# Sign convolution residual block, normalisation, then frequency-domain mixing of spectral filters

A Trainium2 kernel in raw Bass, and a series of changes to it. Each change is traced through the code, then its result is given.

The kernel runs four stages in turn: `prepare`, `norm_and_convolve`, `mix_frequencies` and `finish`, which pass data through DRAM scratch tensors. In `norm_and_convolve`, each of 16 image pairs is centered by a matmul, turned into signs for a nine-tap convolution in seven chunks, normalised, and added to the scaled convolution plus its input to give `x1_t`. In `mix_frequencies`, 32 units pass through a ring of seven PSUM banks that the tensor engine fills, and the scalar and vector engines empty by position parity; inverse chunks lag two units behind. `finish` transforms back and adds the stored `x1`. Every engine follows its own instruction stream, and counting semaphores raised on the producing instructions order the sharing of buffers and banks between engines.

## The inputs

The reference program's inputs, by name, type and shape:

~~~text
x: float32 [32, 64, 56, 56]
L0_conv_weight: float32 [64, 64, 3, 3]
L0_conv_gamma: float32 [64]
L0_conv_beta: float32 [64]
L0_conv_bn_mean: float32 [64]
L0_conv_bn_var: float32 [64]
L0_ffn_sigma: float32 [16]
L0_ffn_phi: float32 [2048, 16]
L0_ffn_M_u: float32 [4, 3, 64, 64]
L0_ffn_M_phi_plus: float32 [4, 16, 64, 64]
L0_ffn_M_phi_minus: float32 [4, 16, 64, 64]
L0_ffn_log_weights: float32 [4]
L0_ffn_gumbel: float32 [4]
~~~

## The kernel

This version passes the check below. Parts that the changes do not touch are left out, as marked.

~~~python
from contextlib import ExitStack
import numpy as np
import concourse.bass as bass
from concourse import mybir
F32 = mybir.dt.float32
BF16 = mybir.dt.bfloat16
F16 = mybir.dt.float16
I32 = mybir.dt.int32
ALU = mybir.AluOpType
ACT = mybir.ActivationFunctionType
AX = mybir.AxisListType.X
NIMG, CH, HGT, WID = 32, 64, 56, 56
TOK = HGT * WID
NBR = 4
KF, KU = 16, 3
PHI_LEN = 2048
NFFT = 4096
NA = 32
NB = TOK // NA
NSLOT = 64
NALPHA = 32
NROW = 2 * NSLOT
NUNIT = NSLOT // 2
NF = 2 * NALPHA
NK = 2 * KF + KU
KI = 64
KROWS = KI + NK
KS = 3 * NK
NPAIR = NIMG // 2
PREFETCHED = (0, 1, NPAIR - 2, NPAIR - 1)
ZCOLS = NIMG * CH + KS
CROWS = 8
NCONV = HGT // CROWS
CW = CROWS * WID
ACH = 4
NTOK = NA // ACH
HALF = NTOK // 2
TW = ACH * 2 * CH
MASKG = 8
NMASK = NA // MASKG
ROWS_A = (NBR - 1) * NK
ROWS_B = NK
M_COLS = CH * CH
M_PIECES = ((0, 0, ROWS_A, 0), (1, 0, ROWS_B, ROWS_A), (1, KI, ROWS_B, ROWS_A))
HALF_TOP = 14
EXPONENT = 0x7F800000
RSQRT_MAGIC = 0x5F3759DF
NEWTON = 3
# ... lines 49 to 52 left out
def constants():
# ... lines 54 to 97 left out
    eye = np.tile(np.eye(NK), (NBR, 1))
    select = np.tile(eye, (1, 3))
# ... lines 100 to 111 left out
def rsqrt_steps(nc, link, y, v, t0, t1):
    rsqrt_guess(nc, link, y, v, t0)
    rsqrt_newton(nc, link, y, v, t0, t1)
# ... lines 115 to 125 left out
RSQRT_STEPS = 2 + 3 * NEWTON
REFINE_STEPS = 4 * NEWTON
def two_by_two(eng, count, body, last_apart=0):
    body(0, 0, 1)
    body(1, 1, 1)
    with eng.Fori(1, (count - last_apart) // 2) as h:
        body(2 * h, 0, h + 1)
        body(2 * h + 1, 1, h + 1)
    for n in range(count - last_apart, count):
        body(n, n % 2, n // 2 + 1)
def known(n, *values):
    return isinstance(n, int) and n in values
def after_wait(eng, sem):
    eng.sem_inc(sem, 1)
def is_first(n):
    return known(n, 0)
def prepare(nc, d, keep):
    with ExitStack() as own:
        def sb(name, shape, dt=F32):
            return own.enter_context(nc.sbuf_tensor(name, shape, dt))
        def sem(name):
            return own.enter_context(nc.semaphore(name))
# ... lines 148 to 164 left out
        p_w = own.enter_context(nc.psum_tensor("p_w", [128, 4, 512], F32))
        p_f = own.enter_context(nc.psum_tensor("p_f", [128, 4, 512], F32))
# ... lines 167 to 173 left out
        def _(sp):
# ... lines 175 to 178 left out
            for h in range(2):
                half = slice(CH * h, CH * h + CH)
                sp.dma_start(w_raw[half, :], d["weight"].rearrange("o i h w -> o (i h w)")).then_inc(loaded["conv"], 16)
                for n, name in enumerate(("gamma", "beta", "bn_mean", "bn_var")):
                    sp.dma_start(bn[half, n:n + 1], d[name].rearrange("(o a) -> o a", a=1)).then_inc(loaded["bn"], 16)
            sp.dma_start(keep["ident"][:], d["c_ident"]).then_inc(loaded["const"], 16)
            sp.dma_start(keep["center"][:], d["c_center"]).then_inc(loaded["const"], 16)
            sp.dma_start(mix[:, 0:4], d["log_weights"].partition_broadcast(128)).then_inc(loaded["mix"], 16)
            sp.dma_start(mix[:, 4:8], d["gumbel"].partition_broadcast(128)).then_inc(loaded["mix"], 16)
            sp.dma_start(keep["low"][:], d["c_low"]).then_inc(loaded["sel"], 16)
            sp.dma_start(s2[:], d["c_step_last"]).then_inc(loaded["mask"], 16)
# ... lines 190 to 195 left out
            for q in range(2):
                sp.dma_start(keep["x_in"][q][:], x_pairs[q]).then_inc(keep["x_loaded"][q], 16)
            sp.wait_ge(filt_saved, 4)
            sp.dma_start(d["z"][:, :, NIMG * CH:ZCOLS], filt_z[:].rearrange("p a n k -> p a (n k)")).then_inc(filt_stored, 16)
            for row, n, src in ((0, KF, d["M_plus"]), (KF, KF, d["M_minus"]), (2 * KF, KU, d["M_u"])):
                for i in range(NBR):
# ... lines 202 to 209 left out
        @block.gpsimd
        def _(pool):
            nc.gpsimd.memset(sig[:, 1, :], 0.25).then_inc(zeroed, 1)
            pool.wait_ge(zeroed, 1)
            pool.wait_ge(loaded["phi"], 48)
            nc.gpsimd.tensor_tensor(sig[:, 2, :], sig[:, 0, :], sig[:, 1, :], ALU.pow).then_inc(pow_done, 1)
            nc.gpsimd.memset(keep["pad"][:], 0.0)
            nc.gpsimd.memset(keep["peaks"][:], 0.0).then_inc(zeroed, 1)
        @block.scalar
        def _(act):
            act.wait_ge(loaded["conv"], 32)
            act.wait_ge(step, 1)
            for h in range(2):
                half = slice(CH * h, CH * h + CH)
                nc.scalar.activation(w_diag[half, :, half], w_raw[half, :].rearrange("o (i t) -> o t i", t=9),
                                     ACT.Sign).then_inc(signed, 1)
            act.wait_ge(exp_in, 1)
            nc.scalar.activation(mix[:, 12:16], mix[:, 12:16], ACT.Exp).then_inc(exp_done, 1)
        @block.tensor
        def _(pe):
            pe.wait_ge(loaded["step1"], 16)
            pe.wait_ge(filt_ready, 1)
            for c in range(4):
                nc.tensor.matmul(p_f[:, c, 0:8 * NK], s1[0:KI, :], filt[:, 8 * c:8 * c + 8, :],
                                 start=True, stop=True).then_inc(filt_dft, 1)
            pe.wait_ge(loaded["const"], 32)
            pe.wait_ge(signed, 2)
            for t in range(9):
                mm = nc.tensor.transpose(p_w[:, t // 4, 128 * (t % 4):128 * (t % 4) + 128], w_diag[:, t, :],
                                         keep["ident"][:])
            mm.then_inc(turned, 1)
        @block.vector
        def _(dve):
            n = [0]
            def link(ins):
                n[0] += 1
                ins.then_inc(step, 1)
                dve.wait_ge(step, n[0])
# ... lines 248 to 256 left out
            link(nc.vector.tensor_reduce(keep["peaks"][0:KI, 2:3], filt[:, :, 0:KF], mybir.AxisListType.XY,
                                         ALU.max, apply_absolute_value=True))
            nc.vector.memset(bn[:, 15:16], 0.0).then_inc(filt_ready, 1)
            dve.wait_ge(loaded["bn"], 128)
            dve.wait_ge(loaded["conv"], 32)
            link(nc.vector.tensor_reduce(bn[:, 4:5], w_raw[:], AX, ALU.add, apply_absolute_value=True))
# ... lines 263 to 275 left out
            link(nc.vector.tensor_copy(keep["conv_w"][:].rearrange("p t o -> p (t o)"),
                                       p_w[:, 0:3, :].rearrange("p a b -> p (a b)")[:, 0:9 * 128]))
            dve.wait_ge(loaded["mix"], 32)
            link(nc.vector.tensor_tensor(mix[:, 8:12], mix[:, 0:4], mix[:, 4:8], ALU.add))
            link(nc.vector.tensor_reduce(mix[:, 16:17], mix[:, 8:12], AX, ALU.max))
            nc.vector.tensor_scalar(mix[:, 12:16], mix[:, 8:12], mix[:, 16:17], None, ALU.subtract).then_inc(exp_in, 1)
            dve.wait_ge(exp_done, 1)
            link(nc.vector.tensor_reduce(mix[:, 17:18], mix[:, 12:16], AX, ALU.add))
# ... lines 284 to 317 left out
def norm_and_convolve(nc, d, keep):
    with ExitStack() as own:
        def sb(name, shape, dt=F32):
            return own.enter_context(nc.sbuf_tensor(name, shape, dt))
        def sem(name):
            return own.enter_context(nc.semaphore(name))
# ... lines 324 to 335 left out
        p_cen = own.enter_context(nc.psum_tensor("p_cen", [128, 2, 512], F32))
        p_conv = own.enter_context(nc.psum_tensor("p_conv", [128, 2, 512], F32))
        p_xt = own.enter_context(nc.psum_tensor("p_xt", [128, 2, 512], F32))
        p_rt = own.enter_context(nc.psum_tensor("p_rt", [128, 2, 512], F32))
        peaks_done, row_peak_done = sem("peaks_done"), sem("row_peak_done")
        (cen_ready, cen_saved, conv_ready, xt_ready, rt_ready, z_ready, sign_done, xt_copied, xt_squared, z_saved,
         y_saved, r_done, sq2_done, sq2_done_late, u_done, ssq1_done, x1_done, u_centered, u_centered_late,
         mean2_done, ssq2_done, guess2_step, rstd2_step, x1_stored, step) = (
            sem(n) for n in (
                "cen_ready", "cen_saved", "conv_ready", "xt_ready", "rt_ready", "z_ready", "sign_done", "xt_copied",
                "xt_squared", "z_saved", "y_saved", "r_done", "sq2_done", "sq2_done_late", "u_done", "ssq1_done",
                "x1_done", "u_centered", "u_centered_late", "mean2_done", "ssq2_done", "guess2_step", "rstd2_step",
                "x1_stored", "norm_step"))
        sp_turn = sem("sp_turn")
        x_pairs = d["x"].rearrange("(q i) c h w -> q (i c) (h w)", i=2)
        block = own.enter_context(nc.Block())
        @block.sync
        def _(sp):
            def load(q, slot):
                sp.dma_start(x_in[slot][:], x_pairs[q]).then_inc(x_loaded[slot], 16)
            def store_z(q):
                sp.wait_ge(z_saved, NTOK * q + 2 * NTOK)
                after_wait(sp, sp_turn)
                sp.dma_start(d["z"][:, :, bass.ds(q * 128, 128)],
                             z_sb[:].rearrange("p c (a n) -> p (c a) n", n=128)).then_inc(z_stored, 16)
            def body(q, slot, use):
                if not known(q, 0, 1):
                    store_z(q - 2)
                sp.wait_ge(x1_done, NTOK * q + NTOK)
                after_wait(sp, sp_turn)
                sp.dma_start(d["x1"][q], x1_t[:].rearrange("p c n -> p (c n)")).then_inc(x1_stored, 16)
                if not known(q, NPAIR - 2, NPAIR - 1):
                    sp.wait_ge(xt_ready, NTOK * q + NTOK)
                    after_wait(sp, sp_turn)
                    sp.wait_ge(r_done, NCONV * q + NCONV)
                    after_wait(sp, sp_turn)
                    load(q + 2, slot)
            sp.sem_inc(z_stored, 16)
            two_by_two(sp, NPAIR, body, last_apart=2)
            store_z(NPAIR - 2)
            store_z(NPAIR - 1)
            sp.wait_ge(x1_stored, 16 * NPAIR)
        @block.tensor
        def _(pe):
            def step1(q, slot, after, c):
                if c == 0:
                    pe.wait_ge(sign_done, NCONV * after + NCONV)
                pe.wait_ge(z_saved, NTOK * q + NTOK + max(c - 1, 0))
                if c % 2 == 0:
                    pe.wait_ge(u_done, 4 * q + c // 2 + 1)
                nc.tensor.matmul(p_cen[:, c % 2, :], keep["step1"][:, c // 2, :], u_t[slot][:, c, :],
                                 start=True, stop=True).then_inc(z_ready, 1)
            def center(q, slot, use, c):
                if c == 0:
                    pe.wait_ge(x_loaded[slot], 16 * use)
                if c >= 2:
                    pe.wait_ge(sign_done, NCONV * q + c - 1)
                elif not known(q, 0, 1, 2) and c == 0:
                    pe.wait_ge(z_saved, NTOK * q - NTOK)
                elif not is_first(q) and c == 0:
                    pe.wait_ge(sign_done, NCONV * q)
                nc.tensor.matmul(p_cen[:, c % 2, 0:CW], keep["center"][:], x_in[slot][:, CW * c:CW * c + CW],
                                 start=True, stop=True).then_inc(cen_ready, 1)
            def turn(q, c):
                if c == 0:
                    pe.wait_ge(r_done, NCONV * q + NCONV)
                if not (is_first(q) and c < 2):
                    pe.wait_ge(x1_done, NTOK * q + c - 1)
                for j in range(ACH):
                    a = ACH * c + j
                    mm = nc.tensor.transpose(p_rt[0:NB, c % 2, 128 * j:128 * j + 128], conv_y[:, a:TOK:NA],
                                             keep["ident"][:])
                mm.then_inc(rt_ready, 1)
            def body(q, slot, use):
                if is_first(q):
                    for c in range(NCONV):
                        center(0, 0, 1, c)
                pe.wait_ge(cen_saved, NCONV * q + NCONV)
                for c in range(NTOK):
                    if not (is_first(q) and c < 2):
                        pe.wait_ge(xt_copied, NTOK * q + c - 1)
                        pe.wait_ge(xt_squared, NTOK * q + c - 1)
                    for j in range(ACH):
                        a = ACH * c + j
                        mm = nc.tensor.transpose(p_xt[0:NB, c % 2, 128 * j:128 * j + 128], x_cen[:, a:TOK:NA],
                                                 keep["ident"][:])
                    mm.then_inc(xt_ready, 1)
                    if not known(q, 0, 1):
                        step1(q - 2, slot, q, c)
                for c in range(NCONV):
                    pe.wait_ge(sign_done, NCONV * q + min(c + 2, NCONV))
                    if not (is_first(q) and c < 2):
                        pe.wait_ge(y_saved, NCONV * q + c - 1)
                    for t in range(9):
                        rows = slice(CROWS * c + t // 3, CROWS * c + t // 3 + CROWS)
                        mm = nc.tensor.matmul(p_conv[:, c % 2, 0:CW], keep["conv_w"][:, t, :],
                                              pad[:, rows, t % 3:t % 3 + WID], start=(t == 0), stop=(t == 8))
                    mm.then_inc(conv_ready, 1)
                last = known(q, NPAIR - 1)
                for c in range(NTOK + 2):
                    if c < NCONV and not last:
                        center(q + 1, 1 - slot, use + slot, c)
                    if c >= 2:
                        turn(q, c - 2)
# ... lines 440 to 444 left out
        def _(act):
            def save_z(q, c):
                if c == 0:
                    act.wait_ge(z_stored, 16 * q + 16)
                act.wait_ge(z_ready, NTOK * q + c + 1)
                nc.scalar.activation(z_sb[:, c, :], p_cen[:, c % 2, :], ACT.Copy).then_inc(z_saved, 1)
            def square2(q, slot):
                act.wait_ge(u_centered, q + 1)
                if not is_first(q):
                    act.wait_ge(ssq2_done, 2 * q - 1)
                nc.scalar.activation(sq2[:, 0:HALF, :], u_t[slot][:, 0:HALF, :], ACT.Square).then_inc(sq2_done, 1)
                if known(q, NPAIR - 1):
                    act.wait_ge(u_centered_late, q + 1)
                    act.wait_ge(ssq2_done, 2 * q)
                    nc.scalar.activation(sq2[:, HALF:NTOK, :], u_t[slot][:, HALF:NTOK, :],
                                         ACT.Square).then_inc(sq2_done_late, 1)
            def signs(q):
                if not is_first(q):
                    act.wait_ge(conv_ready, NCONV * q)
                    act.wait_ge(xt_ready, NTOK * q)
                for c in range(NCONV):
                    act.wait_ge(cen_ready, NCONV * q + c + 1)
                    nc.scalar.activation(x_cen[:, CW * c:CW * c + CW], p_cen[:, c % 2, 0:CW],
                                         ACT.Copy).then_inc(cen_saved, 1)
                    nc.scalar.activation(pad[:, 1 + CROWS * c:1 + CROWS * c + CROWS, 1:1 + WID],
                                         p_cen[:, c % 2, 0:CW].rearrange("p (h w) -> p h w", w=WID),
                                         ACT.Sign).then_inc(sign_done, 1)
            def body(q, slot, use):
                if is_first(q):
                    signs(0)
                if not is_first(q):
                    act.wait_ge(x1_done, NTOK * q)
                for c in range(NTOK):
                    act.wait_ge(xt_ready, NTOK * q + c + 1)
                    nc.scalar.activation(xc_t[:, c, :], p_xt[0:NB, c % 2, :], ACT.Copy).then_inc(xt_copied, 1)
                    if not is_first(q) and c % 4 == 0:
                        act.wait_ge(ssq1_done, 2 * q + c // 4 - 1)
                    nc.scalar.activation(sq1[:, c, :], p_xt[0:NB, c % 2, :], ACT.Square).then_inc(xt_squared, 1)
                    if not known(q, 0, 1):
                        save_z(q - 2, c)
                if not is_first(q):
                    square2(q - 1, 1 - slot)
                    act.wait_ge(rt_ready, NTOK * q)
                for c in range(NCONV):
                    act.wait_ge(conv_ready, NCONV * q + c + 1)
                    nc.scalar.activation(conv_y[:, CW * c:CW * c + CW], p_conv[:, c % 2, 0:CW], ACT.Identity,
                                         bias=keep["bn"][:, 1:2], scale=keep["bn"][:, 0:1]).then_inc(y_saved, 1)
                if not known(q, NPAIR - 1):
                    signs(q + 1)
            act.sem_inc(z_saved, NTOK)
            two_by_two(act, NPAIR, body, last_apart=2)
            for c in range(NTOK):
                save_z(NPAIR - 2, c)
            square2(NPAIR - 1, (NPAIR - 1) % 2)
            for c in range(NTOK):
                save_z(NPAIR - 1, c)
        @block.gpsimd
        def _(pool):
            shape = "p c (g n) -> p (c g) n"
            def normed(q, slot):
                n = [0]
                def link(ins):
                    n[0] += 1
                    ins.then_inc(rstd2_step, 1)
                    pool.wait_ge(rstd2_step, REFINE_STEPS * q + n[0])
                pool.wait_ge(guess2_step, 4 * q + 4)
                rsqrt_refine(nc, link, st2[:, 3, :], st2[:, 6, :], st2[:, 7, :], st2[:, 5, :])
                assert n[0] == REFINE_STEPS
                for c in range(4):
                    v = u_t[slot][:, 2 * c:2 * c + 2, :].rearrange(shape, n=CH)
                    r = st2[:, 3, 16 * c:16 * c + 16].unsqueeze(2).to_broadcast([NB, 16, CH])
                    nc.gpsimd.tensor_tensor(v, v, r, ALU.mult).then_inc(u_done, 1)
            def body(q, slot, use):
                for c in range(NCONV):
                    pool.wait_ge(y_saved, NCONV * q + c + 1)
                    v = conv_y[:, CW * c:CW * c + CW]
                    nc.gpsimd.tensor_tensor(v, v, x_in[slot][:, CW * c:CW * c + CW], ALU.add).then_inc(r_done, 1)
                if not is_first(q):
                    normed(q - 1, 1 - slot)
                if known(q, NPAIR - 1):
                    return
                pool.wait_ge(mean2_done, q + 1)
                if not known(q, 0, 1):
                    pool.wait_ge(z_ready, NTOK * q - NTOK)
                nc.gpsimd.tensor_tensor(u_t[slot][:, HALF:NTOK, :].rearrange(shape, n=CH),
                                        x1_t[:, HALF:NTOK, :].rearrange(shape, n=CH),
                                        st2[:, 0, 32:64].unsqueeze(2).to_broadcast([NB, 32, CH]),
                                        ALU.subtract).then_inc(u_centered_late, 1)
                pool.wait_ge(u_centered_late, q + 1)
                if not is_first(q):
                    pool.wait_ge(ssq2_done, 2 * q)
                v = u_t[slot][:, HALF:NTOK, :]
                nc.gpsimd.tensor_tensor(sq2[:, HALF:NTOK, :], v, v, ALU.mult).then_inc(sq2_done_late, 1)
            nc.gpsimd.memset(st2[:, 7, :], 1.5)
            pool.wait_ge(peaks_done, len(M_PIECES))
            nc.gpsimd.partition_all_reduce(keep["peak"][:], keep["peaks"][:], 128, bass.bass_isa.ReduceOp.max)
            two_by_two(pool, NPAIR, body, last_apart=2)
        @block.vector
        def _(dve):
            STEPS = 1 + RSQRT_STEPS + 2 + 2
            def guess2(q):
                n = [0]
                def link(ins):
                    n[0] += 1
                    ins.then_inc(guess2_step, 1)
                    dve.wait_ge(guess2_step, 4 * q + n[0])
                for h in range(2):
                    dve.wait_ge((sq2_done, sq2_done_late)[h], q + 1)
                    nc.vector.tensor_reduce(st2[:, 1, 32 * h:32 * h + 32],
                                            sq2[:, 4 * h:4 * h + 4, :].rearrange("p c (g n) -> p (c g) n", n=CH),
                                            AX, ALU.add).then_inc(ssq2_done, 1)
                dve.wait_ge(ssq2_done, 2 * q + 2)
                if not is_first(q):
                    dve.wait_ge(u_done, 4 * q)
                link(nc.vector.tensor_scalar(st2[:, 2, :], st2[:, 1, :], 1.0 / CH, 1e-5, ALU.mult, ALU.add))
                link(nc.vector.tensor_scalar(st2[:, 6, :], st2[:, 2, :], -0.5, None, ALU.mult))
                rsqrt_guess(nc, link, st2[:, 3, :], st2[:, 2, :], st2[:, 4, :])
            def body(q, slot, use):
                first = is_first(q)
                n = [0]
                def link(ins):
                    n[0] += 1
                    ins.then_inc(step, 1)
                    dve.wait_ge(step, STEPS * q + n[0])
                for h in range(2):
                    dve.wait_ge(xt_squared, NTOK * q + 4 * h + 4)
                    nc.vector.tensor_reduce(st1[:, 0, 32 * h:32 * h + 32],
                                            sq1[:, 4 * h:4 * h + 4, :].rearrange("p c (g n) -> p (c g) n", n=CH),
                                            AX, ALU.add).then_inc(ssq1_done, 1)
                dve.wait_ge(ssq1_done, 2 * q + 2)
                link(nc.vector.tensor_scalar(st1[:, 1, :], st1[:, 0, :], 1.0 / CH, 1e-6, ALU.mult, ALU.add))
                rsqrt_steps(nc, link, st1[:, 2, :], st1[:, 1, :], st1[:, 3, :], st1[:, 4, :])
                dve.wait_ge(xt_copied, NTOK * q + NTOK)
                for h in range(2):
                    v = xc_t[:, 4 * h:4 * h + 4, :].rearrange("p c (g n) -> p (c g) n", n=CH)
                    link(nc.vector.tensor_tensor(v, v, st1[:, 2, 32 * h:32 * h + 32].unsqueeze(2)
                                                 .to_broadcast([NB, 32, CH]), ALU.mult))
                if not first:
                    guess2(q - 1)
                    dve.wait_ge(u_centered_late, q)
                if not first:
                    dve.wait_ge(x1_stored, 16 * q)
                for c in range(NTOK):
                    dve.wait_ge(rt_ready, NTOK * q + c + 1)
                    nc.vector.tensor_tensor(x1_t[:, c, :], xc_t[:, c, :], p_rt[0:NB, c % 2, :],
                                            ALU.add).then_inc(x1_done, 1)
                for h in range(2):
                    dve.wait_ge(x1_done, NTOK * q + 4 * h + 4)
                    link(nc.vector.tensor_reduce(st2[:, 0, 32 * h:32 * h + 32],
                                                 x1_t[:, 4 * h:4 * h + 4, :].rearrange("p c (g n) -> p (c g) n", n=CH),
                                                 AX, ALU.add))
                nc.vector.tensor_scalar(st2[:, 0, :], st2[:, 0, :], 1.0 / CH, None, ALU.mult).then_inc(mean2_done, 1)
                dve.wait_ge(mean2_done, q + 1)
                if not known(q, 0, 1):
                    dve.wait_ge(z_ready, NTOK * q - NTOK)
                shape = "p c (g n) -> p (c g) n"
                for h, done in ((0, u_centered), (1, u_centered_late))[0:2 if known(q, NPAIR - 1) else 1]:
                    nc.vector.tensor_tensor(u_t[slot][:, HALF * h:HALF * h + HALF, :].rearrange(shape, n=CH),
                                            x1_t[:, HALF * h:HALF * h + HALF, :].rearrange(shape, n=CH),
                                            st2[:, 0, 32 * h:32 * h + 32].unsqueeze(2).to_broadcast([NB, 32, CH]),
                                            ALU.subtract).then_inc(done, 1)
                assert n[0] == STEPS, n[0]
            dve.wait_ge(keep["m_loaded"], 16 * 3 * (NBR + 1))
# ... lines 608 to 618 left out
            def link(ins):
                n[0] += 1
                ins.then_inc(rstd2_step, 1)
                dve.wait_ge(rstd2_step, REFINE_STEPS * q + n[0])
            rsqrt_newton(nc, link, st2[:, 3, :], st2[:, 2, :], st2[:, 4, :], st2[:, 5, :])
            dve.wait_ge(u_centered_late, NPAIR)
            for c in range(4):
                v = u_t[q % 2][:, 2 * c:2 * c + 2, :].rearrange("p c (g n) -> p (c g) n", n=CH)
                r = st2[:, 3, 16 * c:16 * c + 16].unsqueeze(2).to_broadcast([NB, 16, CH])
                nc.vector.tensor_tensor(v, v, r, ALU.mult).then_inc(u_done, 1)
PLAN = [("x", 4), ("h", 16), ("inv", 4), ("mix", 4)]
LAG = 2
RING = 7
def unit_chunks():
    out = []
    for stage, count in PLAN:
        for k in range(count):
            out.append((stage, k, len(out)))
    return out
def chunk_is_there(stage, u):
    return (u >= LAG) if stage == "inv" else (u < NUNIT)
def chunks_until(u, p, engine=None):
    plan = unit_chunks()
# ... lines 642 to 653 left out
def mix_frequencies(nc, d, keep):
    chunks = unit_chunks()
    NCH = len(chunks)
    assert NCH % RING == 0 and NCH % 2 == 0
    pos = {(s, k): p for s, k, p in chunks}
    with ExitStack() as own:
        def sb(name, shape, dt=F32):
            return own.enter_context(nc.sbuf_tensor(name, shape, dt))
        def sem(name):
            return own.enter_context(nc.semaphore(name))
# ... lines 664 to 677 left out
        ring = own.enter_context(nc.psum_tensor("ring", [128, RING, 512], F32))
        p_v = own.enter_context(nc.psum_tensor("p_v", [128, 512], F32))
# ... lines 680 to 687 left out
        M_CHUNKS = CH * CH // 512
        DCH = 512 // CH
        V_PARTS = 3
        saved = [sem("saved_by_act"), sem("saved_by_dve")]
        M_SCALE, V_SCALE, UNSCALE, M_LOW, V_LOW, V_MINUS = 8, 9, 10, 12, 13, 14
# ... lines 693 to 698 left out
        def _(sp):
            def load_z(u, slot):
                sp.dma_start(z_in[slot][:], z_units[u]).then_inc(z_loaded[slot], 16)
                sp.dma_start(fwd[slot][:], d["c_fwd"][u]).then_inc(z_loaded[slot], 16)
            def body(u, slot, use):
                if not known(u, NUNIT - 2, NUNIT - 1):
                    sp.wait_ge(chunk_ready, chunks_until(u, pos["x", 3]))
                    after_wait(sp, sp_turn)
                    load_z(u + 2, slot)
                for e in range(2):
                    sp.wait_ge(saved[e], chunks_until(u, pos["mix", 3], e))
                after_wait(sp, sp_turn)
                sp.dma_start(y_in[slot], y1[slot][:]).then_inc(y_stored, 16)
                sp.wait_ge(y_stored, 16 * u + 16)
                after_wait(sp, sp_turn)
                for h in range(2):
                    sp.dma_start(yt[slot][64 * h:64 * h + 64].rearrange("p c i r e -> p c (i r e)"), y_out[slot, h]
                                 ).then_inc(yt_loaded[slot], 16)
                sp.dma_start(inv[slot][:].rearrange("p r n -> p (r n)"), d["c_inv"][u]).then_inc(yt_loaded[slot], 16)
            def load_x1(n):
                q, tile = PREFETCHED[n], keep["x1_early"][n]
                sp.dma_start(tile[0:NB].rearrange(keep["x1_shapes"][n]), d["x1"][q]).then_inc(keep["x1_early_loaded"], 16)
            sp.wait_ge(keep["z_stored"], 16 * NPAIR + 16)
            load_z(0, 0)
            load_z(1, 1)
            sp.wait_ge(m_saved, M_CHUNKS)
            for u in range(4):
                body(u, u % 2, u // 2 + 1)
            for n in range(len(PREFETCHED)):
                load_x1(n)
            with sp.Fori(2, NUNIT // 2 - 1) as h:
                body(2 * h, 0, h + 1)
                body(2 * h + 1, 1, h + 1)
            for u in (NUNIT - 2, NUNIT - 1):
                body(u, u % 2, u // 2 + 1)
        @block.gpsimd
        def _(pool):
            def store(v, slot):
                for e in range(2):
                    pool.wait_ge(saved[e], chunks_until(v + LAG, pos["inv", 3], e))
                after_wait(pool, pool_turn)
                for c in range(2):
                    for s in range(2):
                        nc.gpsimd.dma_start(w_units[v, c, s], wf[slot][64 * c:64 * c + 64, s].rearrange(
                            "p h (q i) e -> p (h q) (i e)", i=2)).then_inc(w_stored[slot], 16)
            for v in range(2):
                store(v, v)
            with pool.Fori(1, NUNIT // 2 - 1) as h:
                store(2 * h, 0)
                store(2 * h + 1, 1)
            for v in (NUNIT - 2, NUNIT - 1):
                store(v, v % 2)
            for t in range(2):
                pool.wait_ge(w_stored[t], 64 * (NUNIT // 2))
        def bank_free(eng, u, p):
            if not isinstance(u, int):
                w, at = (u, p - RING) if p >= RING else (u - 1, p - RING + NCH)
                eng.wait_ge(saved[at % 2], chunks_until(w, at, at % 2))
                return
            before = [(w, at) for w in range(u + 1) for stage, _, at in chunks
                      if chunk_is_there(stage, w) and at % RING == p % RING and (w < u or at < p)]
            if before:
                w, at = before[-1]
                eng.wait_ge(saved[at % 2], chunks_until(w, at, at % 2))
        def all_saved(eng, u, p):
            for e in range(2):
                eng.wait_ge(saved[e], chunks_until(u, p, e))
        @block.tensor
        def _(pe):
# ... lines 768 to 773 left out
            def x_chunk(u, slot, k, bank):
                for j in range(4):
                    at = CH * (8 * k + 2 * j)
                    mm = nc.tensor.matmul(bank[:, 128 * j:128 * j + 128], z_in[slot][:, at:at + 2 * CH], fwd[slot][:],
                                          start=True, stop=True)
                return mm
# ... lines 780 to 796 left out
                        mm = nc.tensor.matmul(bank[32 * j:32 * j + 32, 128 * i:128 * i + 128], xf[:, f, :],
                                              hf[:, f, :, :].rearrange("p r e -> p (r e)"),
                                              start=True, stop=True, tile_position=(0, 32 * j))
                return mm
            def inverse(u, slot, use):
                pe.wait_ge(yt_loaded[slot], 48 * (use - 1))
                for k in range(4):
                    bank_free(pe, u, pos["inv", k])
                after_wait(pe, pe_turn)
                for r in range(2):
                    for k in range(4):
                        h, s = divmod(k, 2)
                        rows = slice(32 * k, 32 * k + 32)
                        bank = ring[:, pos["inv", k] % RING, :]
                        for c in range(2):
                            mm = nc.tensor.matmul(bank[64 * c:64 * c + 64, :], inv[slot][rows, r, :],
                                                  yt[slot][rows, c, :, r, :], start=(r == 0), stop=(r == 1),
                                                  tile_position=(32 * k, 64 * c))
                        if r == 1:
                            mm.then_inc(chunk_ready, 1)
            def body(u, slot, use):
                head, tail = not (isinstance(u, int) and u >= NUNIT), not known(u, 0, 1)
                if head:
                    filters(u, slot, use)
                for stage, k, p in chunks:
                    if stage == "inv":
                        if tail and k == 0:
                            inverse(u, slot, use)
                        continue
                    if not head:
                        continue
                    bank_free(pe, u, p)
                    bank = ring[:, p % RING, :]
                    if stage == "x":
                        mm = x_chunk(u, slot, k, bank)
                    elif stage == "h":
                        mm = h_chunk(u, k, bank)
                    else:
                        mm = mix_chunk(u, k, bank)
                    mm.then_inc(chunk_ready, 1)
# ... lines 837 to 849 left out
        def m_bank(c):
            return ring[0:KS, c % RING, :].rearrange("k (d e) -> k e d", e=CH)
# ... lines 852 to 879 left out
        @block.scalar
        def _(act):
            def copy(dst, src):
                return nc.scalar.activation(dst, src, ACT.Copy)
            act.wait_ge(scaled, 1)
            for c in range(M_CHUNKS):
                act.wait_ge(m_ready, c + 1)
                nc.scalar.activation(m_high[:, c, :, :], m_bank(c), ACT.Copy, scale=sc[0:KS, M_LOW:M_LOW + 1]
                                     ).then_inc(m_rounded, 1)
            unit = saver(act, 0, copy)
            units(act, unit)
            unit(NUNIT, 0, NUNIT // 2 + 1)
            unit(NUNIT + 1, 1, NUNIT // 2 + 1)
        @block.vector
        def _(dve):
            def copy(dst, src):
                return nc.vector.tensor_copy(dst, src)
            n = [0]
            def link(ins):
                n[0] += 1
                ins.then_inc(scale_step, 1)
                dve.wait_ge(scale_step, n[0])
            def split_filters(u):
# ... lines 903 to 909 left out
                nc.vector.scalar_tensor_tensor(v_turned[:, 0, :], both[:, 1, :], minus, v_high[:, 1, :],
                                               ALU.mult, ALU.add).then_inc(v_saved, 1)
                nc.vector.scalar_tensor_tensor(v_turned[:, 1, :], both[:, 0, :], scale, v_high[:, 0, :],
                                               ALU.mult, ALU.subtract).then_inc(v_saved, 1)
# ... lines 914 to 941 left out
            def body(u, slot, use):
                if not (isinstance(u, int) and u >= NUNIT):
                    split_filters(u)
                unit(u, slot, use)
# ... lines 946 to 948 left out
def finish(nc, d, keep):
    with ExitStack() as own:
        def sb(name, shape, dt=F32):
            return own.enter_context(nc.sbuf_tensor(name, shape, dt))
        def sem(name):
            return own.enter_context(nc.semaphore(name))
# ... lines 955 to 957 left out
        p_out = own.enter_context(nc.psum_tensor("p_out", [128, 4, 512], F32))
        p_turn = own.enter_context(nc.psum_tensor("p_turn", [128, 4, 512], F32))
# ... lines 960 to 966 left out
        BANKS, LAG = 4, 2
# ... lines 968 to 974 left out
        def _(sp):
            def load_w(q, slot):
                sp.dma_start(w_in[slot][:], w_pairs[q]).then_inc(w_loaded[slot], 16)
            def load_x1(q, slot):
                sp.dma_start(x1_in[slot][:], d["x1"][q]).then_inc(x1_loaded[slot], 16)
            def body(q, slot, use):
                if known(q, NPAIR - 1):
                    return
                if not is_first(q):
                    sp.wait_ge(out_ready, NTOK * q)
                    after_wait(sp, sp_turn)
                load_w(q + 1, 1 - slot)
                if is_first(q):
                    load_x1(2, 0)
                    load_x1(3, 1)
                elif not known(q + 1, 2, 3, *PREFETCHED):
                    sp.wait_ge(turned, NTOK * q)
                    after_wait(sp, sp_turn)
                    load_x1(q + 1, 1 - slot)
            load_w(0, 0)
            for q in range(4):
                body(q, q % 2, q // 2 + 1)
            with sp.Fori(2, NPAIR // 2 - 2) as h:
                body(2 * h, 0, h + 1)
                body(2 * h + 1, 1, h + 1)
            for q in range(NPAIR - 4, NPAIR):
                body(q, q % 2, q // 2 + 1)
        @block.gpsimd
        def _(pool):
            def body(q, slot, use):
                pool.wait_ge(out_saved, NTOK * q + NTOK)
                after_wait(pool, pool_turn)
                nc.gpsimd.dma_start(out_pairs[q], out_sb[slot][:].rearrange("p b a -> p (b a)")
                                    ).then_inc(out_stored[slot], 16)
            two_by_two(pool, NPAIR, body)
            for s in range(2):
                pool.wait_ge(out_stored[s], 16 * (NPAIR // 2))
        @block.tensor
        def _(pe):
# ... lines 1014 to 1030 left out
            def body(q, slot, use):
                for c in range(NTOK):
                    last_step(q, slot, use, c)
                    if c >= LAG:
                        turn(q, slot, c - LAG)
                    elif not is_first(q):
                        turn(q - 1, 1 - slot, NTOK + c - LAG)
# ... lines 1038 to 1047 left out
        def _(dve):
            def body(q, slot, use):
                if known(q, *PREFETCHED):
                    dve.wait_ge(keep["x1_early_loaded"], 16 * len(PREFETCHED))
                else:
                    dve.wait_ge(x1_loaded[slot], 16 * (use - 1))
                total = x1_of(q, slot)
                for c in range(NTOK):
                    dve.wait_ge(out_ready, NTOK * q + c + 1)
                    v = total[:, 512 * c:512 * c + 512]
                    nc.vector.tensor_tensor(v, p_out[0:NB, c % BANKS, :], v, ALU.add).then_inc(summed, 1)
            two_by_two(dve, NPAIR, body, last_apart=2)
        @block.scalar
        def _(act):
            def body(q, slot, use):
                if not known(q, 0, 1):
                    act.wait_ge(out_stored[slot], 16 * (use - 1))
                for c in range(NTOK):
                    act.wait_ge(turned, NTOK * q + c + 1)
                    nc.scalar.activation(out_sb[slot][:, :, ACH * c:ACH * c + ACH],
                                         p_turn[:, c % BANKS, 0:ACH * NB].rearrange("p (a b) -> p b a", b=NB),
                                         ACT.Copy).then_inc(out_saved, 1)
            two_by_two(act, NPAIR, body)
def build(nc, d):
    d["z"] = nc.dram_tensor("z_scratch", [NROW, NA, ZCOLS], F32).ap()
    d["w"] = nc.dram_tensor("w_scratch", [NPAIR, NROW, NA, 128], F32).ap()
    d["y"] = nc.dram_tensor("y_scratch", [2, 16, 128, 128], F32).ap()
    d["x1"] = nc.dram_tensor("x1_scratch", [NPAIR, NB, NA * 128], F32).ap()
    with ExitStack() as ctx:
        def sb(name, shape, dt=F32):
            return ctx.enter_context(nc.sbuf_tensor(name, shape, dt))
        keep = {
# ... lines 1080 to 1091 left out
            "m_loaded": ctx.enter_context(nc.semaphore("m_loaded")),
            "z_sb": sb("z_sb", [NROW, NTOK, TW]),
            "z_stored": ctx.enter_context(nc.semaphore("z_stored")),
            "x1_early_loaded": ctx.enter_context(nc.semaphore("x1_early_loaded")),
        }
        with ExitStack() as early:
            keep["x_in"] = [early.enter_context(nc.sbuf_tensor(f"x_in{i}", [128, TOK], F32)) for i in range(2)]
            keep["x_loaded"] = [early.enter_context(nc.semaphore(f"x_loaded{i}")) for i in range(2)]
            keep["pad"] = early.enter_context(nc.sbuf_tensor("signs_padded", [128, HGT + 2, WID + 2], BF16))
# ... lines 1101 to 1106 left out
_INS = {
# ... lines 1108 to 1112 left out
def kernel(**inputs):
# ... lines 1114 to 1118 left out
    for name, a in {**given, **constants()}.items():
        arrays["in_" + name] = a
        d[name] = nc.dram_tensor("in_" + name, a.shape, mybir.dt.from_np(a.dtype), kind="ExternalInput").ap()
    d["out"] = nc.dram_tensor("out_dram", given["x"].shape, F32, kind="ExternalOutput").ap()
# ... lines 1123 to 1126 left out
~~~

## The check

Each version is built for the chip and then run in the instruction-level simulator with its race detector on. The run must end, and the outputs must be finite and agree with the reference within bounds. A version can fail by a data race (a PSUM bank conflict among them), a semaphore race, a deadlock, NaN or inf, wrong values, a read of memory that it has not written, or a refusal by the build. The simulator fills memory that was never written with NaN and refuses most reads of bytes that still belong to an earlier tile.

## Change 1, to the kernel above

~~~diff
--- before.py
+++ after.py
@@ -343,7 +343,7 @@
          mean2_done, ssq2_done, guess2_step, rstd2_step, x1_stored, step) = (
             sem(n) for n in (
                 "cen_ready", "cen_saved", "conv_ready", "xt_ready", "rt_ready", "z_ready", "sign_done", "xt_copied",
-                "xt_squared", "z_saved", "y_saved", "r_done", "sq2_done", "sq2_done_late", "u_done", "ssq1_done",
+                "xt_squared", "z_saved", "x_biased", "r_done", "sq2_done", "sq2_done_late", "u_done", "ssq1_done",
                 "x1_done", "u_centered", "u_centered_late", "mean2_done", "ssq2_done", "guess2_step", "rstd2_step",
                 "x1_stored", "norm_step"))
         sp_turn = sem("sp_turn")
@@ -425,7 +425,7 @@
                 for c in range(NCONV):
                     pe.wait_ge(sign_done, NCONV * q + min(c + 2, NCONV))
                     if not (is_first(q) and c < 2):
-                        pe.wait_ge(y_saved, NCONV * q + c - 1)
+                        pe.wait_ge(r_done, NCONV * q + c - 1)
                     for t in range(9):
                         rows = slice(CROWS * c + t // 3, CROWS * c + t // 3 + CROWS)
                         mm = nc.tensor.matmul(p_conv[:, c % 2, 0:CW], keep["conv_w"][:, t, :],
~~~

The change creates the semaphore unpacked as `y_saved` under the string "x_biased", and makes the tensor engine's convolution loop wait on `r_done` instead of `y_saved` before reusing a `p_conv` bank. Two things are to be checked: whether each `r_done` count waited for implies that the scalar engine has read that bank, and whether the gpsimd adds can reach that count while the tensor engine waits.

The scalar engine's activation for chunk `c` reads `p_conv[:, c % 2, 0:CW]` and carries `.then_inc(y_saved, 1)`. The gpsimd add for that chunk starts behind `pool.wait_ge(y_saved, NCONV * q + c + 1)` and carries `.then_inc(r_done, 1)`. An `r_done` of m takes m finished adds, so one of them is number m or higher and began after `y_saved` reached m. The wait for `NCONV * q + c - 1` thus covers chunk `c - 2`, the bank's previous user. With seven chunks, bank 0 passes from chunk 6 to the next pair's chunk 0; there `turn(q - 1, 0)`, earlier on the tensor engine, has already waited for 7q.

The adds of pair q wait only for `y_saved`. From pair 1 on the gpsimd reaches them behind `mean2_done` of q, and the turns behind that count precede this loop, as does the `step1` whose `z_ready` it also waits for; in pair 0 it waits for `peaks_done`, which the unchanged `turn(0, 0)` needs as well. Chunk 2 waits for 7q + 1, which is the add of chunk 0, whose activation waits for chunk 0's `conv_ready`, behind counts that come before this loop; each later chunk looks back two in the same way. The string is a label, and every user goes through the variable `y_saved`.

Verdict: it passes the check.

Result: the version passed the check.

## Change 2, to the kernel above

~~~diff
--- before.py
+++ after.py
@@ -339,7 +339,7 @@
         p_rt = own.enter_context(nc.psum_tensor("p_rt", [128, 2, 512], F32))
         peaks_done, row_peak_done = sem("peaks_done"), sem("row_peak_done")
         (cen_ready, cen_saved, conv_ready, xt_ready, rt_ready, z_ready, sign_done, xt_copied, xt_squared, z_saved,
-         y_saved, r_done, sq2_done, sq2_done_late, u_done, ssq1_done, x1_done, u_centered, u_centered_late,
+         x_biased, r_done, sq2_done, sq2_done_late, u_done, ssq1_done, x1_done, u_centered, u_centered_late,
          mean2_done, ssq2_done, guess2_step, rstd2_step, x1_stored, step) = (
             sem(n) for n in (
                 "cen_ready", "cen_saved", "conv_ready", "xt_ready", "rt_ready", "z_ready", "sign_done", "xt_copied",
@@ -425,7 +425,7 @@
                 for c in range(NCONV):
                     pe.wait_ge(sign_done, NCONV * q + min(c + 2, NCONV))
                     if not (is_first(q) and c < 2):
-                        pe.wait_ge(y_saved, NCONV * q + c - 1)
+                        pe.wait_ge(r_done, NCONV * q + c - 1)
                     for t in range(9):
                         rows = slice(CROWS * c + t // 3, CROWS * c + t // 3 + CROWS)
                         mm = nc.tensor.matmul(p_conv[:, c % 2, 0:CW], keep["conv_w"][:, t, :],
@@ -458,7 +458,7 @@
                     act.wait_ge(ssq2_done, 2 * q)
                     nc.scalar.activation(sq2[:, HALF:NTOK, :], u_t[slot][:, HALF:NTOK, :],
                                          ACT.Square).then_inc(sq2_done_late, 1)
-            def signs(q):
+            def signs(q, slot):
                 if not is_first(q):
                     act.wait_ge(conv_ready, NCONV * q)
                     act.wait_ge(xt_ready, NTOK * q)
@@ -469,9 +469,11 @@
                     nc.scalar.activation(pad[:, 1 + CROWS * c:1 + CROWS * c + CROWS, 1:1 + WID],
                                          p_cen[:, c % 2, 0:CW].rearrange("p (h w) -> p h w", w=WID),
                                          ACT.Sign).then_inc(sign_done, 1)
+                    v = x_in[slot][:, CW * c:CW * c + CW]
+                    nc.scalar.activation(v, v, ACT.Identity, bias=keep["bn"][:, 1:2]).then_inc(x_biased, 1)
             def body(q, slot, use):
                 if is_first(q):
-                    signs(0)
+                    signs(0, 0)
                 if not is_first(q):
                     act.wait_ge(x1_done, NTOK * q)
                 for c in range(NTOK):
@@ -484,13 +486,8 @@
                         save_z(q - 2, c)
                 if not is_first(q):
                     square2(q - 1, 1 - slot)
-                    act.wait_ge(rt_ready, NTOK * q)
-                for c in range(NCONV):
-                    act.wait_ge(conv_ready, NCONV * q + c + 1)
-                    nc.scalar.activation(conv_y[:, CW * c:CW * c + CW], p_conv[:, c % 2, 0:CW], ACT.Identity,
-                                         bias=keep["bn"][:, 1:2], scale=keep["bn"][:, 0:1]).then_inc(y_saved, 1)
                 if not known(q, NPAIR - 1):
-                    signs(q + 1)
+                    signs(q + 1, 1 - slot)
             act.sem_inc(z_saved, NTOK)
             two_by_two(act, NPAIR, body, last_apart=2)
             for c in range(NTOK):
@@ -515,10 +512,6 @@
                     r = st2[:, 3, 16 * c:16 * c + 16].unsqueeze(2).to_broadcast([NB, 16, CH])
                     nc.gpsimd.tensor_tensor(v, v, r, ALU.mult).then_inc(u_done, 1)
             def body(q, slot, use):
-                for c in range(NCONV):
-                    pool.wait_ge(y_saved, NCONV * q + c + 1)
-                    v = conv_y[:, CW * c:CW * c + CW]
-                    nc.gpsimd.tensor_tensor(v, v, x_in[slot][:, CW * c:CW * c + CW], ALU.add).then_inc(r_done, 1)
                 if not is_first(q):
                     normed(q - 1, 1 - slot)
                 if known(q, NPAIR - 1):
@@ -542,7 +535,14 @@
         @block.vector
         def _(dve):
             STEPS = 1 + RSQRT_STEPS + 2 + 2
-            def guess2(q):
+            def add_conv(q, slot, c):
+                dve.wait_ge(x_biased, NCONV * q + c + 1)
+                dve.wait_ge(conv_ready, NCONV * q + c + 1)
+                if not is_first(q) and c == 0:
+                    dve.wait_ge(rt_ready, NTOK * q)
+                nc.vector.scalar_tensor_tensor(conv_y[:, CW * c:CW * c + CW], p_conv[:, c % 2, 0:CW], keep["bn"][:, 0:1],
+                                               x_in[slot][:, CW * c:CW * c + CW], ALU.mult, ALU.add).then_inc(r_done, 1)
+            def guess2(q, between=()):
                 n = [0]
                 def link(ins):
                     n[0] += 1
@@ -553,6 +553,9 @@
                     nc.vector.tensor_reduce(st2[:, 1, 32 * h:32 * h + 32],
                                             sq2[:, 4 * h:4 * h + 4, :].rearrange("p c (g n) -> p (c g) n", n=CH),
                                             AX, ALU.add).then_inc(ssq2_done, 1)
+                    if h == 0:
+                        for args in between:
+                            add_conv(*args)
                 dve.wait_ge(ssq2_done, 2 * q + 2)
                 if not is_first(q):
                     dve.wait_ge(u_done, 4 * q)
@@ -571,16 +574,23 @@
                     nc.vector.tensor_reduce(st1[:, 0, 32 * h:32 * h + 32],
                                             sq1[:, 4 * h:4 * h + 4, :].rearrange("p c (g n) -> p (c g) n", n=CH),
                                             AX, ALU.add).then_inc(ssq1_done, 1)
+                add_conv(q, slot, 0)
+                add_conv(q, slot, 1)
                 dve.wait_ge(ssq1_done, 2 * q + 2)
                 link(nc.vector.tensor_scalar(st1[:, 1, :], st1[:, 0, :], 1.0 / CH, 1e-6, ALU.mult, ALU.add))
                 rsqrt_steps(nc, link, st1[:, 2, :], st1[:, 1, :], st1[:, 3, :], st1[:, 4, :])
+                add_conv(q, slot, 2)
+                add_conv(q, slot, 3)
                 dve.wait_ge(xt_copied, NTOK * q + NTOK)
                 for h in range(2):
                     v = xc_t[:, 4 * h:4 * h + 4, :].rearrange("p c (g n) -> p (c g) n", n=CH)
                     link(nc.vector.tensor_tensor(v, v, st1[:, 2, 32 * h:32 * h + 32].unsqueeze(2)
                                                  .to_broadcast([NB, 32, CH]), ALU.mult))
-                if not first:
-                    guess2(q - 1)
+                    add_conv(q, slot, 4 + h)
+                if first:
+                    add_conv(q, slot, 6)
+                else:
+                    guess2(q - 1, ((q, slot, 6),))
                     dve.wait_ge(u_centered_late, q)
                 if not first:
                     dve.wait_ge(x1_stored, 16 * q)
~~~

The change has the scalar engine add the bias to `x_in` in place, and the vector engine's new `add_conv` scale `p_conv`, add `x_in` and write `conv_y`. Two things are to be checked: whether each `x_in` slice is rewritten only after `center`'s matmul has read it, and whether the order of the `add_conv` calls lets every wait on `r_done`, `conv_ready` and `rt_ready` be met.

In `signs`, `act.wait_ge(cen_ready, NCONV * q + c + 1)` stands ahead of the new activation on `v`, and `center`'s matmul for chunk `c` raises that count after reading the same 448 columns. `center(q + 1, 1 - slot, ...)` and `signs(q + 1, 1 - slot)` name the same slot. `add_conv` reads the slice behind `x_biased` of 7q + c + 1, and the reload of the slot waits for `r_done` of 7q + 7. The rewrite falls between the two reads.

The `add_conv` calls run in the order 0 to 6. The matmuls of chunks 0 and 1 wait for 7q - 1 and 7q, which the previous pair supplied; chunk `c` from 2 on waits for add `c - 2`, already ahead of add `c`. Between the adds the vector engine waits for `xt_copied` and, before add 6, for `sq2_done`. The scalar engine issues both before `signs(q + 1)`, and `square2(q - 1)` needs only counts from the vector engine's previous body. That body also waited for `rt_ready` up to 8q, so `conv_y` has been transposed.

Verdict: it passes the check.

Result: the version passed the check.

## Change 3, on top of change 2

This one passes the check and is taken as given; a later change starts from it.

~~~diff
--- before.py
+++ after.py
@@ -343,7 +343,7 @@
          mean2_done, ssq2_done, guess2_step, rstd2_step, x1_stored, step) = (
             sem(n) for n in (
                 "cen_ready", "cen_saved", "conv_ready", "xt_ready", "rt_ready", "z_ready", "sign_done", "xt_copied",
-                "xt_squared", "z_saved", "y_saved", "r_done", "sq2_done", "sq2_done_late", "u_done", "ssq1_done",
+                "xt_squared", "z_saved", "x_biased", "r_done", "sq2_done", "sq2_done_late", "u_done", "ssq1_done",
                 "x1_done", "u_centered", "u_centered_late", "mean2_done", "ssq2_done", "guess2_step", "rstd2_step",
                 "x1_stored", "norm_step"))
         sp_turn = sem("sp_turn")
@@ -636,13 +636,14 @@
                 v = u_t[q % 2][:, 2 * c:2 * c + 2, :].rearrange("p c (g n) -> p (c g) n", n=CH)
                 r = st2[:, 3, 16 * c:16 * c + 16].unsqueeze(2).to_broadcast([NB, 16, CH])
                 nc.vector.tensor_tensor(v, v, r, ALU.mult).then_inc(u_done, 1)
-PLAN = [("x", 4), ("h", 16), ("inv", 4), ("mix", 4)]
+PLAN = [("x", 4), ("h", 8), ("inv", 4), ("h", 8), ("mix", 4)]
 LAG = 2
 RING = 7
 def unit_chunks():
     out = []
     for stage, count in PLAN:
-        for k in range(count):
+        done = sum(1 for name, _, _ in out if name == stage)
+        for k in range(done, done + count):
             out.append((stage, k, len(out)))
     return out
 def chunk_is_there(stage, u):
@@ -810,7 +811,7 @@
                 return mm
             def inverse(u, slot, use):
                 pe.wait_ge(yt_loaded[slot], 48 * (use - 1))
-                for k in range(4):
+                for k in range(4) if isinstance(u, int) else (2, 3):
                     bank_free(pe, u, pos["inv", k])
                 after_wait(pe, pe_turn)
                 for r in range(2):
@@ -835,7 +836,8 @@
                         continue
                     if not head:
                         continue
-                    bank_free(pe, u, p)
+                    if (stage, k) != ("mix", 0):
+                        bank_free(pe, u, p)
                     bank = ring[:, p % RING, :]
                     if stage == "x":
                         mm = x_chunk(u, slot, k, bank)
~~~

## Change 4, on top of change 2

~~~diff
--- before.py
+++ after.py
@@ -343,7 +343,7 @@
          mean2_done, ssq2_done, guess2_step, rstd2_step, x1_stored, step) = (
             sem(n) for n in (
                 "cen_ready", "cen_saved", "conv_ready", "xt_ready", "rt_ready", "z_ready", "sign_done", "xt_copied",
-                "xt_squared", "z_saved", "y_saved", "r_done", "sq2_done", "sq2_done_late", "u_done", "ssq1_done",
+                "xt_squared", "z_saved", "x_biased", "r_done", "sq2_done", "sq2_done_late", "u_done", "ssq1_done",
                 "x1_done", "u_centered", "u_centered_late", "mean2_done", "ssq2_done", "guess2_step", "rstd2_step",
                 "x1_stored", "norm_step"))
         sp_turn = sem("sp_turn")
@@ -579,18 +579,13 @@
                 dve.wait_ge(ssq1_done, 2 * q + 2)
                 link(nc.vector.tensor_scalar(st1[:, 1, :], st1[:, 0, :], 1.0 / CH, 1e-6, ALU.mult, ALU.add))
                 rsqrt_steps(nc, link, st1[:, 2, :], st1[:, 1, :], st1[:, 3, :], st1[:, 4, :])
-                add_conv(q, slot, 2)
-                add_conv(q, slot, 3)
                 dve.wait_ge(xt_copied, NTOK * q + NTOK)
                 for h in range(2):
                     v = xc_t[:, 4 * h:4 * h + 4, :].rearrange("p c (g n) -> p (c g) n", n=CH)
                     link(nc.vector.tensor_tensor(v, v, st1[:, 2, 32 * h:32 * h + 32].unsqueeze(2)
                                                  .to_broadcast([NB, 32, CH]), ALU.mult))
-                    add_conv(q, slot, 4 + h)
-                if first:
-                    add_conv(q, slot, 6)
-                else:
-                    guess2(q - 1, ((q, slot, 6),))
+                if not first:
+                    guess2(q - 1)
                     dve.wait_ge(u_centered_late, q)
                 if not first:
                     dve.wait_ge(x1_stored, 16 * q)
~~~

The change creates `x_biased` under its own string name and removes the `add_conv` calls for chunks 2 to 6, leaving those for chunks 0 and 1. Two things are to be checked: whether every slice of `conv_y` is written before `turn` transposes it, and whether `r_done` reaches each count that the convolution loop, `turn` and the sync engine's load wait for.

`add_conv(q, slot, 0)` and `add_conv(q, slot, 1)` write columns 0 to 895 of `conv_y`, 448 each. No remaining call writes columns 896 to 3135, while `turn` transposes `conv_y[:, a:TOK:NA]` across all 3136. That is a fault, but `turn(0, 0)` stands behind the convolution loop and its own wait for `r_done` of 7, so those waits come first.

`r_done` now rises by two per pair. In pair 0 the loop waits for `NCONV * q + c - 1`: chunk 2 needs 1, chunk 3 needs 2, and chunk 4 needs 3. After both adds the count is 2, so the tensor engine stops at chunk 4 with `conv_ready` at 4. The third increment belongs to the vector engine's body of pair 1. In pair 0 that engine first waits for `rt_ready` of 1, which `turn(0, 0)` raises, and that comes after the blocked loop. The scalar engine waits in `signs(1)` for `conv_ready` of 7 and the gpsimd for `mean2_done` of 1. The circle is closed.

Verdict: it deadlocks.

Result: the version deadlocked.

~~~text
DeadlockException: Deadlock detected!
simulate(): machine quiescent with 44 timeline(s) still parked — deadlock:
  core 0 I-1862: parked on SemWait { wait: SyncWait { sync_type: semaphore, id: 128, ant_name: Some("conv_ready"), wait_mode: sem_ge_imm, wait_value: Some(7), wait_reg: None }, receive_overhead_ns: 4 }
  core 0 I-2416: parked on SemWait { wait: SyncWait { sync_type: semaphore, id: 145, ant_name: Some("mean2_done"), wait_mode: sem_ge_imm, wait_value: Some(1), wait_reg: None }, receive_overhead_ns: 35 }
  core 0 I-2418: parked on DeviceAcquire { device: Engine { engine: Pool, component: WAIT_STAGE }, role: OTHER, parts: DeviceParts { mask: 65535, mode: 0 } }
  core 0 I-2420: parked on DeviceAcquire { device: Engine { engine: Pool, component: WAIT_STAGE }, role: OTHER, parts: DeviceParts { mask: 65535, mode: 0 } }
[cut]
~~~

## Change 5, on top of change 3

~~~diff
--- before.py
+++ after.py
@@ -811,7 +811,7 @@
                 return mm
             def inverse(u, slot, use):
                 pe.wait_ge(yt_loaded[slot], 48 * (use - 1))
-                for k in range(4) if isinstance(u, int) else (2, 3):
+                for k in (2, 3):
                     bank_free(pe, u, pos["inv", k])
                 after_wait(pe, pe_turn)
                 for r in range(2):
~~~

The change makes `inverse` call `bank_free` only for chunks 2 and 3 in every unit, where units with an integer `u` previously called it for all four. Two things are to be checked: whether in unit `NUNIT` those waits cover the last readers of the `ring` banks of `inv` 0 and 1, and whether they do so in the other units with an integer `u`.

In the version it starts from, `PLAN` puts inv at positions 12 to 15 and mix at 24 to 27. Even positions count on `saved_by_act`, odd ones on `saved_by_dve`. Unit `NUNIT`, 32, has no head, so its inv banks were last used in unit 31. Inv 2 is bank 0 and waits for position 21; inv 3 is bank 1 and waits for position 22. Inv 0 is bank 5, last used by mix 2, position 26, which the scalar engine reads. A `saved_by_act` count through 22 leaves 24 and 26 open, and `yt_loaded[0]` of 768 reaches back only to unit 30. The matmul of inv 0 writes bank 5 unordered with that read. Inv 1 has the same fault in bank 6 against mix 3, position 27, but `inverse` writes k of 0 first.

In unit 33 the last users are positions 12 to 15 of unit 32, and waits for 14 and 15 cover 12 and 13. In a full unit, waits for 7 and 8 cover 5 and 6. The break in unit 32 is a real bank collision.

Verdict: it fails with a data race.

Result: the version failed with a data race.

~~~text
PsumBankConflict: PSUM bank conflict (core 0): PE WRITE(ring) and the earlier Activation READ(ring) both use PSUM bank 5, partitions 0-31, and nothing orders them: the earlier instruction is Activation instruction #1384 and engine PE is only synchronized with Activation instructions through #1382. Two engines may not access one 2048-byte PSUM bank within the same 32-partition quadrant at the same time, reads included and whether or not their bytes overlap (here partitions 0-127 on Activation and 0-63 on PE): the bank is one single-ported RAM per partition and the hardware does not arbitrate. On trn2 the NEFF runs to completion and NRT reports TRAINIUM_NC_ERROR_TYPE_PSUM_COLLISION (NRT_EXEC_COMPLETED_WITH_ERR, code 1004), a colliding read can return corrupted data and a colliding Activation or DVE write is mostly dropped; measured for every pairing of a PE write, an Activation read or write and a DVE read or write in one block, clean across quadrants and across banks. Order the two with a semaphore wait, or put them on different banks. (neuron-cc's scheduler fences such pairs, in a pass concourse does not run; Tile serializes the accesses to each PSUM bank.)
[cut]
~~~

## Change 6, on top of change 2

~~~diff
--- before.py
+++ after.py
@@ -343,7 +343,7 @@
          mean2_done, ssq2_done, guess2_step, rstd2_step, x1_stored, step) = (
             sem(n) for n in (
                 "cen_ready", "cen_saved", "conv_ready", "xt_ready", "rt_ready", "z_ready", "sign_done", "xt_copied",
-                "xt_squared", "z_saved", "y_saved", "r_done", "sq2_done", "sq2_done_late", "u_done", "ssq1_done",
+                "xt_squared", "z_saved", "x_biased", "r_done", "sq2_done", "sq2_done_late", "u_done", "ssq1_done",
                 "x1_done", "u_centered", "u_centered_late", "mean2_done", "ssq2_done", "guess2_step", "rstd2_step",
                 "x1_stored", "norm_step"))
         sp_turn = sem("sp_turn")
@@ -574,8 +574,6 @@
                     nc.vector.tensor_reduce(st1[:, 0, 32 * h:32 * h + 32],
                                             sq1[:, 4 * h:4 * h + 4, :].rearrange("p c (g n) -> p (c g) n", n=CH),
                                             AX, ALU.add).then_inc(ssq1_done, 1)
-                add_conv(q, slot, 0)
-                add_conv(q, slot, 1)
                 dve.wait_ge(ssq1_done, 2 * q + 2)
                 link(nc.vector.tensor_scalar(st1[:, 1, :], st1[:, 0, :], 1.0 / CH, 1e-6, ALU.mult, ALU.add))
                 rsqrt_steps(nc, link, st1[:, 2, :], st1[:, 1, :], st1[:, 3, :], st1[:, 4, :])
~~~

The change creates `x_biased` under its own string name and removes the `add_conv` calls for chunks 0 and 1, leaving those for chunks 2 to 6. Two things are to be checked: whether `r_done` can reach the counts that the convolution loop waits for before `add_conv` of chunk 2 gets its `conv_ready`, and whether `conv_y` is fully written, and only after `turn` has read its old contents.

`r_done` rises only in `add_conv`, and the vector engine's first call in pair 0 is now `add_conv(q, slot, 2)`. It waits for `conv_ready` of `NCONV * q + c + 1`, which is 3. On the tensor engine, chunks 0 and 1 of pair 0 skip the bank wait and bring `conv_ready` to 2. Chunk 2 then waits for `r_done` of `NCONV * q + c - 1`, which is 1, and `r_done` is 0.

The circle has two steps. Chunk 2's matmuls need an add to finish, and the first add needs chunk 2's matmuls. Behind it the scalar engine waits in `signs(1)` for `conv_ready` of 7, and the gpsimd for `mean2_done` of 1.

For `conv_y`, columns 0 to 895 lose their only writer, a second fault that `turn` would read; but `turn(0, 0)` lies after the blocked loop and wants `r_done` of 7, where five adds remain per pair. The overwriting side holds: the previous body's `x1_t` loop waits for `rt_ready` up to 8q, so the old contents have been transposed.

Verdict: it deadlocks.

Result: the version deadlocked.

~~~text
DeadlockException: Deadlock detected!
simulate(): machine quiescent with 36 timeline(s) still parked — deadlock:
  core 0 I-1862: parked on SemWait { wait: SyncWait { sync_type: semaphore, id: 128, ant_name: Some("conv_ready"), wait_mode: sem_ge_imm, wait_value: Some(7), wait_reg: None }, receive_overhead_ns: 4 }
  core 0 I-2416: parked on SemWait { wait: SyncWait { sync_type: semaphore, id: 145, ant_name: Some("mean2_done"), wait_mode: sem_ge_imm, wait_value: Some(1), wait_reg: None }, receive_overhead_ns: 35 }
  core 0 I-2418: parked on DeviceAcquire { device: Engine { engine: Pool, component: WAIT_STAGE }, role: OTHER, parts: DeviceParts { mask: 65535, mode: 0 } }
  core 0 I-2420: parked on DeviceAcquire { device: Engine { engine: Pool, component: WAIT_STAGE }, role: OTHER, parts: DeviceParts { mask: 65535, mode: 0 } }
[cut]
~~~
